# A change to a kernel

A Trainium2 kernel in raw Bass. Each change is traced through the code before it is run; then its result is given, and at the end why.

## The inputs

From the reference program:

~~~python
kernel_name = 'mk_seq_postln_d2_jaxref_r8_47fc44'
~~~

The reference program's inputs, by name, type and shape:

~~~text
L0_attn_hidden_states: float32 [4, 256, 256]
L0_attn_Wq: float32 [3072, 256]
L0_attn_Wk: float32 [3072, 256]
L0_attn_Wv: float32 [2048, 256]
L0_attn_Wo: float32 [256, 2048]
L0_ffn_W1: float32 [1024, 256]
L0_ffn_W2: float32 [256, 1024]
L0_ffn_W3: float32 [1024, 256]
L1_attn_norm1_w: float32 [256]
L1_attn_wq: float32 [256, 128]
L1_attn_wk: float32 [256, 128]
L1_attn_wv: float32 [256, 256]
L1_attn_w_ig: float32 [256, 8]
L1_attn_b_ig: float32 [8]
L1_attn_w_fg: float32 [256, 8]
L1_attn_b_fg: float32 [8]
L1_attn_w_og: float32 [256, 256]
L1_attn_mh_w: float32 [256]
L1_attn_w_out: float32 [256, 256]
L1_attn_norm2_w: float32 [256]
L1_attn_w_gate: float32 [256, 1024]
L1_attn_w_up: float32 [256, 1024]
L1_attn_w_down: float32 [1024, 256]
L1_ffn_w_gate: int8 [256, 1024]
L1_ffn_w_up: int8 [256, 1024]
L1_ffn_w_down: int8 [1024, 256]
L1_ffn_s_gate: float32 [1024]
L1_ffn_s_up: float32 [1024]
L1_ffn_s_down: float32 [256]
~~~

## The kernel

This version passes the check below. Parts that the changes do not touch are left out, as marked.

~~~python
import math
import numpy as np
import concourse.bass as bass
from concourse import mybir
from contextlib import ExitStack
F32 = mybir.dt.float32
F32R = mybir.dt.float32r
I8 = mybir.dt.int8
ACT = mybir.ActivationFunctionType
ALU = mybir.AluOpType
AX = mybir.AxisListType
P = 128
B, S, D = 4, 256, 256
# ... lines 14 to 22 left out
RING = 5
# ... lines 24 to 27 left out
def attention(nc, keep, x_tok, x_T, w_att, w_ffn0, w2_raw, rope, ident_d, had_d):
# ... lines 29 to 31 left out
    both = keep["both"] = ExitStack()
# ... lines 33 to 36 left out
    with ExitStack() as ctx:
# ... lines 38 to 54 left out
        raw = sb("raw", [P, RING, PIECE], F32)
# ... lines 56 to 85 left out
        raw_in = [sem(f"raw_in{i}") for i in range(RING)]
# ... lines 87 to 159 left out
        def _(sp):
# ... lines 161 to 188 left out
            def load_second(i):
                sp.wait_ge(w_split, i + 1)
                sp.wait_ge(raw_in[i], 16)
                sp.dma_start(raw[:, i, :], w_att[0, :, RING + i, :]).then_inc(raw_in[i], 16)
# ... lines 193 to 211 left out
            def emit(s, k, g):
                last_group = k == 13 or k == 14
                pieces = FT if last_group else GP
                def load(i):
                    src = w_ffn0[:, i, :] if last_group else w_att[g + 1, :, i, :]
                    sp.dma_start(raw[:, i % RING, :], src).then_inc(raw_in[i % RING], 16)
                if k % 4 == 1:
                    for i in range(RING):
                        sp.wait_ge(w_split, GP * (g + 1) - RING + i + 1)
                        sp.wait_ge(raw_in[i], 32)
                        load(i)
                if k % 4 == 2:
                    for i in range(RING, pieces):
                        sp.wait_ge(w_split, GP * (g + 1) + i - RING + 1)
                        sp.wait_ge(raw_in[i % RING], 48)
# ... lines 227 to 241 left out
        def _(pe):
# ... lines 243 to 249 left out
            def project(out, p, toks):
                for c in range(2):
                    w = slice((2 * (p % 2) + c) * P, (2 * (p % 2) + c + 1) * P)
                    at = 2 * (p // 2)
                    last = three(out[:, c * S:(c + 1) * S], [(WBh[:, at + t, w], WBl[:, at + t, w]) for t in range(KT)],
                                 [(xTh[:, t, toks], xTl[:, t, toks]) for t in range(KT)])
                return last
            def rope_piece(s, k, p):
# ... lines 258 to 266 left out
                project(rope_bank(k, p), p, slice(b * S, b * S + S)).then_inc(rope_ready, 1)
# ... lines 268 to 285 left out
            def piece(s, k, p):
# ... lines 287 to 291 left out
                if p < 6:
                    last = project(out, p, slice(b * S, b * S + S))
# ... lines 294 to 461 left out
        def plan(text):
            return [(word[0], int(word[1:])) for word in text.split()]
# ... lines 464 to 466 left out
        def _(act):
# ... lines 468 to 494 left out
            def weight_piece(i, g, free):
                act.wait_ge(*free)
                act.wait_ge(raw_in[i % RING], 32 * g + 16 * (i // RING + 1))
                act.activation(weights(i, True), raw[:, i % RING, :], ACT.Copy).then_inc(w_hi, 1)
# ... lines 499 to 542 left out
            for what, i in START_ACT:
# ... lines 544 to 546 left out
                elif what == "w":
                    act.wait_ge(raw_in[i % RING], 16 * (i // RING + 1))
                    act.activation(weights(i, True), raw[:, i % RING, :], ACT.Copy).then_inc(w_hi, 1)
# ... lines 550 to 567 left out
        def _(dve):
# ... lines 569 to 664 left out
            for what, i in START_DVE:
# ... lines 666 to 669 left out
                elif what == "w":
                    dve.wait_ge(w_hi, i + 1)
                    dve.tensor_tensor(weights(i, False), raw[:, i % RING, :], weights(i, True).bitcast(F32),
# ... lines 673 to 692 left out
        def _(pool):
# ... lines 694 to 707 left out
            def split_piece(n, i):
                pool.wait_ge(w_hi, n + 1)
                pool.tensor_tensor(weights(i, False), raw[:, i % RING, :], weights(i, True).bitcast(F32),
# ... lines 711 to 796 left out
def layers(nc, keep, wl_d, wg_d, bg_d, cols_d, mask_d, wm_d, w8_d, sdown_d, out_d):
    xTh, xTl, WBh, WBl, xres, ident, stage, QKh, QKl = (
        keep[k] for k in ("xTh", "xTl", "WBh", "WBl", "xres", "ident", "stage", "QKh", "QKl"))
    with keep["both"], ExitStack() as ctx:
# ... lines 801 to 814 left out
        raw = sb("raw2", [P, RING, PIECE])
# ... lines 816 to 852 left out
        OUTS = pb("OUTS", (P, 2, 512))
        TB, X = keep["TB"], keep["X"]
        names = """wl_in wg_in small_in consts_set wg_hi wg_split wl_hi wl_split int8_in int8_done wm_hi wm_split
            ln_stats ln_aggr ln_var rstd_ready x_new ssq_ready ms_ready rms_ready xs_ready xs_copied
            xt_ready xt_hi xt_split x_added scaled stored
            bgs_ready qk_ready qk_hi qk_split vog_ready v_taken og_ready gates_ready gates_tanh sp_ready
            chain_step m_ready nm_ready m_out masked_rows rows_ready gcol_ready enm_ready
            st_ready e_ready c_ready pv_ready vt_ready back_ready taken abs_ready nn_ready n2_ready n2_squared sq_ready msq_ready hv_ready
            hsc_ready hs_ready ho_ready hoT_ready hoT_hi hoT_split wo_ready x1_ready x1_mid""".split()
        s_ = {n: sem("l_" + n) for n in names}
# ... lines 863 to 865 left out
        wm_in = [sem(f"l_wm_in{i}") for i in range(RING)]
# ... lines 867 to 909 left out
        def act_ssq(act, k, c):
            x_done, read = settle(act, (N_LN[1] if k == 1 else 0) + c + 1, N_T[k] + c)
            act.wait_ge(s_["x_new" if k == 1 else "x1_ready"], x_done)
            act.wait_ge(s_["xt_ready"], read)
            for t in range(TT):
                last = act.activation(xs[:, t, :], rms_src(k)[:, c, t, :], ACT.Square, accum_out=ssq[:, t:t + 1])
            last.then_inc(s_["ssq_ready"], 1)
# ... lines 917 to 929 left out
        def pe_T(pe, k, c):
            n = N_T[k] + c
            if k in N_RMS:
                pe.wait_ge(s_["xs_ready"], N_RMS[k] + c + 1)
            elif k == 3:
                pe.wait_ge(s_["xs_copied"], c + 1)
            else:
                pe.wait_ge(s_["x_new"], N_LN[k] + c + 1)
            if not (isinstance(n, int) and n == 0):
                pe.wait_ge(s_["xt_split"], n)
            for f in range(KT):
                for t in range(TT):
                    src = xs[:, t, f * P:(f + 1) * P] if k else res_v[:, c, t, f * P:(f + 1) * P]
                    last = pe.transpose(TB[:, f * S + t * P:f * S + (t + 1) * P], src, ident[:, :])
            last.then_inc(s_["xt_ready"], 1)
# ... lines 945 to 997 left out
        def ffn_pe(pe, kind, first_hook=None, second_hook=None):
# ... lines 999 to 1052 left out
            def hook(k, c, ht):
                if k == 0 and ht == 4:
                    pe_T(pe, 0, B - 2)
                if ht == t_step(kind, k):
                    pe_T(pe, k, c)
# ... lines 1058 to 1064 left out
        def ffn_act(act, kind, first_hook=None, second_hook=None):
# ... lines 1066 to 1081 left out
            def hook(k, c, ht):
                if k == 0 and ht == 5:
                    act_hi(act, 0, B - 2)
                if ht == 3 and k in N_RMS:
                    act_ssq(act, k, c)
# ... lines 1087 to 1110 left out
                u, y = UG[ht % 4][:, S:2 * S], gb[:, ht % 2, 0:S]
                if kind == 2:
                    dve.scalar_tensor_tensor(y, u, cols[:, C_SU + ht:C_SU + ht + 1], ga[:, ht % 2, 0:S],
                                             ALU.mult, ALU.mult).then_inc(q["gated"], 1)
                else:
                    dve.tensor_tensor(y, u, ga[:, ht % 2, 0:S], ALU.mult).then_inc(q["gated"], 1)
            def lo(c, ht):
                dve.wait_ge(q["f_hi"], FT * c + ht + 1)
                dve.tensor_tensor(fl[:, ht, :], gb[:, ht % 2, 0:S], fh[:, ht, :].bitcast(F32),
                                  ALU.subtract).then_inc(q["f_lo"], 1)
            def step(c, ht, first):
                gate(c, ht, first)
                if ht:
                    lo(c, ht - 1)
                elif not first:
                    lo(c - 1, FT - 1)
            chunks(dve, kind, step, lambda k, c, ht: dve_hook(dve, kind, k, c, ht), first_hook, second_hook)
            lo(B - 1, FT - 1)
        PAIRS = HM // 2
        def stack(c, i):
            return WI[:, 3 * c + i, :]
        heads_v = OUTS[:, :, :].rearrange("p t (h n) -> p t h n", h=HM)[:, :, :, 0:DH + 1]
        gate_sums = [bank[0:2 * 32, i * S:(i + 1) * S] for bank in (X[:, :], OUTS[:, 1, :]) for i in range(2)]
        hraw_v = hraw[:, :, :].rearrange("p t (h n) -> p t h n", h=HM)
        def mlp_place(i, hi):
            if i < FT:
                return (WBh if hi else WBl)[:, i, :]
            at = slice(2 * (i - FT), 2 * (i - FT) + 2)
            return (WDh if hi else WDl)[:, at, :].rearrange("p a d -> p (a d)")
        KIND_OF = {1: 0, 3: 1, 4: 2}
        def dve_hook(dve, kind, k, c, ht):
            late = kind == 2 and k == BEFORE[2]
            if k == 0 and ht == 1:
                dve_apply(dve, 0, B - 2)
            if k == 0 and ht == 5:
                dve_lo(dve, 0, B - 2)
            if ht == (0 if late else 2) and k in KIND_OF:
                add_out(dve, KIND_OF[k], c)
            if ht == (4 if late or k == 4 else 2) and k != 2:
                dve_stats(dve, k, c)
            if ht == (6 if late or k == 4 else 3) and k != 2:
                dve_apply(dve, k, c)
            if ht == 4 and k in N_RMS:
                dve_xs(dve, k, c)
            if k in N_T and t_step(kind, k) is not None and ht == t_step(kind, k) + 1:
                dve_lo(dve, k, c)
        def ffn_pool(pool, kind, extra=None):
            def one(k, c):
                if k != 2:
                    pool_ln(pool, k, c)
                if k in N_RMS:
                    pool_rms(pool, k, c)
            if kind:
                one(BEFORE[kind], B - 1)
            with pool.Fori(1, B) as c:
                one(AFTER[kind], c - 1)
                if extra:
                    extra(c)
        block = ctx.enter_context(nc.Block())
        @block.sync
        def _(sp):
            sp.dma_start(cols[:, :], cols_d).then_inc(s_["small_in"], 16)
            sp.dma_start(bg[:, :], bg_d).then_inc(s_["small_in"], 16)
            sp.dma_start(mask[:, :], mask_d).then_inc(s_["small_in"], 16)
            sp.dma_start(sdown[:, :], sdown_d.broadcast_to([P, D])).then_inc(s_["small_in"], 16)
            sp.dma_start(stage1[:, 0:2 * KT * WIDE], wg_d).then_inc(s_["wg_in"], 16)
            sp.dma_start(raw[:, :, :], wl_d).then_inc(s_["wl_in"], 16)
            for i in range(RING):
                sp.wait_ge(s_["wl_split"], i + 1)
                sp.dma_start(raw[:, i, :], wm_d[:, i, :]).then_inc(wm_in[i], 16)
            def m_first(quarter):
                at = slice(2 * quarter, 2 * quarter + 2)
                sp.dma_start(A[0][:, at, :], scr_m[0:1, at, :].broadcast_to([P, 2, S + P])).then_inc(quarter_in[quarter], 16)
            def m_rows(c, half):
                at = slice(4 * half, 4 * half + 4)
                if c > 1:
                    sp.wait_ge(s_["e_ready"], HM * (c - 2) + 4 * half + 4)
                sp.dma_start(A[c % 2][:, at, :], scr_m[c:c + 1, at, :].broadcast_to([P, 4, S + P])).then_inc(a_half[c % 2][half], 16)
            def more(lo_, hi_):
                for i in range(lo_, hi_):
# ... lines 1191 to 1197 stand in the diff
            sp.dma_start(out_rows[:, S:S + P], M[:, P:S]).then_inc(s_["m_out"], 16)
# ... lines 1199 to 1205 stand in the diff
            sp.wait_ge(s_["wm_split"], 12)
            sp.dma_start(raw8_words, w8_d).then_inc(s_["int8_in"], 16)
            with sp.Fori(0, B - 1) as c:
                sp.wait_ge(s_["x_new"], N_LN[4] + c + 1)
                sp.dma_start(out_d.rearrange("(c t p) d -> c p t d", p=P, t=TT)[c], res_v[:, c, :, :]).then_inc(s_["stored"], 16)
            for t in range(TT):
                sp.wait_ge(s_["x_new"], N_LN[4] + B + t)
                sp.dma_start(out_d.rearrange("(c t p) d -> c p t d", p=P, t=TT)[B - 1, :, t, :],
                             res_v[:, B - 1, t, :]).then_inc(s_["stored"], 16)
            sp.wait_ge(s_["stored"], 16 * (B + 1))
        @block.tensor
        def _(pe):
            ffn_pe(pe, 0)
            def six(out, lhs, rhs):
                for t in range(KT):
                    pe.matmul(out, lhs[t][0], rhs[t][0], start=(t == 0), stop=False)
                    pe.matmul(out, lhs[t][0], rhs[t][1], start=False, stop=False)
                    last = pe.matmul(out, lhs[t][1], rhs[t][0], start=False, stop=(t == KT - 1))
                return last
            def x_parts(c):
                return [(xh_v[:, t, c, :], xl_v[:, t, c, :]) for t in range(KT)]
            def project_gates(c, n=1):
                pe.wait_ge(s_["xt_split"], N_T[1] + c + n)
# ... lines 1229 to 1234 stand in the diff
                        last = pe.matmul(out, w[:, t, :], x[:, t, c:c + n, :], start=(t == 0 and i == 0),
                                         stop=(t == KT - 1 and i == 2))
                last.then_inc(s_["gates_ready"], 1)
            def project_part(c, i, which=range(2)):
                if c == 0:
                    pe.wait_ge(s_["wl_split"], LP - 1)
                else:
                    pe.wait_ge(s_["qk_split"], 2 * c - 1 + i)
                for n in which:
                    w = slice((2 * i + n) * P, (2 * i + n + 1) * P)
                    last = six(UG[i][:, n * S:(n + 1) * S], [(WLh[:, t, w], WLl[:, t, w]) for t in range(KT)],
                               x_parts(c))
                if which[-1] == 1:
                    last.then_inc(s_["qk_ready"], 1)
            def project_vog(c, t):
                if c:
                    pe.wait_ge(s_["og_ready"], 2 * (c - 1) + t + 1)
                rows = slice(t * P, (t + 1) * P)
                six(UG[2 + t][:, :], [(xh_v[:, f, c, rows], xl_v[:, f, c, rows]) for f in range(KT)],
                    [(WLh[:, 2 + f, :], WLl[:, 2 + f, :]) for f in range(KT)]).then_inc(s_["vog_ready"], 1)
            def project(c):
                project_part(c, 0)
                project_part(c, 1)
                project_vog(c, 0)
                project_vog(c, 1)
            def rows_T():
                pe.wait_ge(s_["nm_ready"], 1)
                for i, row in enumerate((gr, nm)):
                    for t in range(TT):
                        at = (2 * i + t) * P
                        last = pe.transpose(X[:, at:at + P], row[:, t * P:(t + 1) * P], ident[:, :])
                last.then_inc(s_["rows_ready"], 1)
            def scores(c, h):
                r, n = slice(32 * (h % 4), 32 * (h % 4) + 32), (h // 4) * S
                if h == 0:
                    pe.wait_ge(s_["qk_split"], 2 * B if c == 0 else 2 * (c + 1))
                if c or h >= 2:
                    pe.wait_ge(s_["c_ready"], HM * c + h - 1)
                bank = UG[h % 2]
                for keys, q, out in ((n, slice(n, n + S), bank[:, 0:S]), (n + P, slice(n + P, n + S), bank[:, S:S + P])):
                    pe.matmul(out, stack(c, 1)[r, keys:keys + P], stack(c, 0)[r, q], start=True, stop=False)
                    last = pe.matmul(out, stack(c, 2)[r, keys:keys + P], stack(c, 0)[r, q], start=False, stop=True)
                last.then_inc(s_["st_ready"], 1)
            def values(c, pair):
                two = (2 * pair, 2 * pair + 1)
                pe.wait_ge(s_["c_ready"], HM * c + 2 * pair + 2)
                if c == 0 and pair == 0:
                    pe.wait_ge(s_["og_ready"], TT * B)
                if c or pair >= 2:
                    pe.wait_ge(s_["vt_ready"], HM // 2 * c + pair - 1)
                w = [weight_buf[(HM * c + h) % 4] for h in two]
                out = [UG[2 + pair % 2][i * 64:i * 64 + DH + 1, 0:S] for i in range(2)]
                for i, h in enumerate(two):
                    pe.matmul(out[i][:, 0:P], V1[:, c, 0, h, :], w[i][:, 0:P], start=True, stop=True)
                for i, h in enumerate(two):
                    pe.matmul(out[i][:, P:S], V1[:, c, 0, h, :], w[i][:, P:S], start=True, stop=False)
                for i, h in enumerate(two):
                    pe.matmul(out[i][:, P:S], V1[:, c, 1, h, :], w[i][:, S:S + P], start=False,
                              stop=True).then_inc(s_["pv_ready"], 1)
            def back(c, pair):
                pe.wait_ge(s_["vt_ready"], HM // 2 * c + pair + 1)
                if c and pair == 0:
                    pe.wait_ge(s_["taken"], c)
                for t in range(TT):
                    last = pe.transpose(OUTS[:, t, pair * P:pair * P + PAIR], gt[0:PAIR, pair % 2, t * P:(t + 1) * P],
                                        ident[0:PAIR, 0:PAIR])
                last.then_inc(s_["back_ready"], 1)
            def heads_T(c):
                pe.wait_ge(s_["ho_ready"], c + 1)
                if c:
                    pe.wait_ge(s_["x1_ready"], c)
                else:
                    pe.wait_ge(s_["enm_ready"], 1)
                for f in range(KT):
                    for t in range(TT):
                        last = pe.transpose(X[:, f * S + t * P:f * S + (t + 1) * P], ho[:, t, f * P:(f + 1) * P],
                                            ident[:, :])
                last.then_inc(s_["hoT_ready"], 1)
            def project_out(c):
                pe.wait_ge(s_["hoT_split"], c + 1)
                if c == 0:
                    pe.wait_ge(s_["wl_split"], LP)
                for t in range(TT):
                    rows = slice(t * P, (t + 1) * P)
                    last = six(X[:, t * D:(t + 1) * D], [(hTh[:, f, rows], hTl[:, f, rows]) for f in range(KT)],
                               [(WLh[:, 4, f * D:(f + 1) * D], WLl[:, 4, f * D:(f + 1) * D]) for f in range(KT)])
                last.then_inc(s_["wo_ready"], 1)
            def keep_busy(n):
                for _ in range(n):
                    pe.matmul(TB[:, :], WLh[:, 1, 0:P], WLh[:, 2, :], start=True, stop=True)
            def heads(c):
                if c == 0:
                    scores(0, 0)
                    scores(0, 1)
                    keep_busy(4)
                for pair in range(PAIRS):
                    if pair + 1 < PAIRS:
                        scores(c, 2 * pair + 2)
                        scores(c, 2 * pair + 3)
                    elif c + 1 < B:
                        scores(c + 1, 0)
                        scores(c + 1, 1)
                    if pair == 2 and c >= 2:
                        project_out(c - 2)
                    if (c, pair) in ((2, 0), (2, 1), (3, 0)):
                        keep_busy(1)
                    values(c, pair)
                    if pair:
                        back(c, pair - 1)
                    elif c:
                        back(c - 1, PAIRS - 1)
                    if pair == 0 and c >= 2:
# ... lines 1347 to 1363 stand in the diff
            rows_T()
            project(3)
            for c in range(B):
                heads(c)
            def finish_heads(k, c, ht):
                if ht == 0:
                    back(3, PAIRS - 1)
                if ht == 1:
                    heads_T(2)
                    pe_T(pe, 2, 1)
                if ht == 2:
                    project_out(2)
                if ht == 5:
                    heads_T(3)
                if ht == 6:
                    pe_T(pe, 2, 2)
                if ht == 7:
                    project_out(3)
            def finish_last(ht):
                if ht == 2:
                    pe_T(pe, 2, 3)
            ffn_pe(pe, 1, finish_heads, finish_last)
            def turn_last(ht):
                if ht == 0:
                    pe_T(pe, 3, 3)
            ffn_pe(pe, 2, None, turn_last)
        @block.scalar
        def _(act):
            ffn_act(act, 0)
            act.wait_ge(s_["wg_in"], 16)
            act.activation(WG_parts[0], wg_f, ACT.Copy).then_inc(s_["wg_hi"], 1)
            act.wait_ge(s_["small_in"], 16 * 4)
            act.activation(nn[:, 0:1], cols[:, C_LO:C_LO + 1], ACT.Exp)
            def evac_q(c):
                act.wait_ge(s_["qk_ready"], 2 * c + 1)
                if c:
                    act.wait_ge(s_["qk_split"], 2 * c - 1)
                act.activation(q_hi, UG[0][:, :], ACT.Copy).then_inc(s_["qk_hi"], 1)
            def evac_k(c):
                act.wait_ge(s_["qk_ready"], 2 * c + 2)
                act.activation(stack(c, 1), UG[1][:, :], ACT.Copy,
                               scale=cols[:, C_SIGN:C_SIGN + 1]).then_inc(s_["qk_hi"], 1)
            def evac_og(c):
                for t in range(TT):
                    act.wait_ge(s_["v_taken"], 2 * c + t + 1)
                    act.activation(og_v[:, c, t, :], UG[2 + t][:, D:2 * D], ACT.Tanh, scale=0.5).then_inc(s_["og_ready"], 1)
            def gates_tanh(c):
                act.wait_ge(s_["gates_ready"], max(c, 1))
                if c == 0:
                    act.wait_ge(s_["bgs_ready"], 1)
                for n in range(2):
                    at = slice(32 * n, 32 * n + 32)
                    last = act.activation(gt[32 * c:32 * c + 32, n, :], gate_sums[c][at, :], ACT.Tanh, scale=1.0 / CAP,
                                          bias=bgs[at, n:n + 1])
                last.then_inc(s_["gates_tanh"], 1)
            def gates_exp():
                act.wait_ge(s_["gates_tanh"], B)
                act.activation(gt[:, 1, :], gt[:, 1, :], ACT.Exp, scale=-CAP).then_inc(s_["gates_tanh"], 1)
            def gates_log():
                act.wait_ge(s_["gates_tanh"], B + 1)
                act.activation(gt[:, 1, :], gt[:, 1, :], ACT.Ln, bias=1.0).then_inc(s_["sp_ready"], 1)
            def exp_nm():
                act.wait_ge(s_["gcol_ready"], 1)
                act.activation(enm[:, :, :], X[:, S:2 * S].rearrange("p (t h) -> p t h", t=TT),
                               ACT.Exp).then_inc(s_["enm_ready"], 1)
            def decay(c, h):
                if h % 2 == 0:
                    act.wait_ge(s_["masked_rows"], HM // 2 * c + h // 2 + 1)
                if c or h >= 4:
                    act.wait_ge(s_["c_ready"], HM * c + h - 3)
                e, a, at = decay_buf[(HM * c + h) % 4], A[c % 2], 32 * c + h
                act.activation(e[:, 0:S], a[:, h, 0:S], ACT.Exp, scale=-1.0, bias=gcol[:, 0, at:at + 1])
                act.activation(e[:, S:S + P], a[:, h, S:S + P], ACT.Exp, scale=-1.0,
                               bias=gcol[:, 1, at:at + 1]).then_inc(s_["e_ready"], 1)
            def take_pair(c, pair):
                act.wait_ge(s_["pv_ready"], HM * c + 2 * pair + 2)
                if c or pair >= 2:
                    act.wait_ge(s_["back_ready"], HM // 2 * c + pair - 1)
                act.activation(gt[0:PAIR, pair % 2, :], UG[2 + pair % 2][0:PAIR, 0:S], ACT.Copy).then_inc(s_["vt_ready"], 1)
            def take(c):
                act.wait_ge(s_["back_ready"], HM // 2 * (c + 1))
                if c:
                    act.wait_ge(s_["ho_ready"], c)
                act.activation(hraw_v, heads_v, ACT.Copy).then_inc(s_["taken"], 1)
            def squares(c):
                act.wait_ge(s_["taken"], c + 1)
                if c:
                    act.wait_ge(s_["hoT_ready"], c)
                for t in range(TT):
                    last = act.activation(ho[:, t, :].rearrange("p (h n) -> p h n", h=HM),
                                          hraw_v[:, t, :, 0:DH], ACT.Square, scale=math.sqrt(4.0 / DH))
                last.then_inc(s_["sq_ready"], 1)
            def hoT(c):
                act.wait_ge(s_["hoT_ready"], c + 1)
                if c:
                    act.wait_ge(s_["wo_ready"], c)
                for f in range(KT):
                    last = act.activation(hTh[:, f, :], X[:, f * S:(f + 1) * S], ACT.Copy,
                                          scale=cols[:, C_MH + f:C_MH + f + 1])
                last.then_inc(s_["hoT_hi"], 1)
            def mlp_hi(lo_, hi_):
                for i in range(lo_, hi_):
                    act.wait_ge(wm_in[i % RING], 16 * (i // RING + 1))
# ... lines 1467 to 1498 stand in the diff
            decay(0, 1)
            evac_og(3)
            decay(0, 2)
            decay(0, 3)
            for c in range(B):
                for pair in range(PAIRS):
                    if pair:
                        take_pair(c, pair - 1)
                    elif c:
                        take_pair(c - 1, PAIRS - 1)
                    if pair == 1 and c:
                        take(c - 1)
                    if pair == 1 and c >= 2:
                        hoT(c - 2)
                    if pair == 1 and c:
                        squares(c - 1)
                    for u in (HM * c + 2 * pair + 4, HM * c + 2 * pair + 5):
                        if u < HM * B:
                            decay(u // HM, u % HM)
                    if pair == 2 and c >= 3:
                        act_hi(act, 2, c - 3)
                    if pair == 3 and c >= 2:
                        act_ssq(act, 2, c - 2)
            take_pair(3, PAIRS - 1)
            def finish_heads(k, c, ht):
                if ht == 0:
                    take(3)
                    hoT(2)
                    squares(3)
                if ht == 2:
                    act_hi(act, 2, 1)
                if ht == 4:
                    act_ssq(act, 2, 2)
                if ht == 6:
                    hoT(3)
                if ht == 7:
                    act_hi(act, 2, 2)
            def finish_last(ht):
                if ht == 0:
                    act_ssq(act, 2, 3)
                if ht == 3:
                    act_hi(act, 2, 3)
            ffn_act(act, 1, finish_heads, finish_last)
            def round_last(ht):
                if ht == 1:
                    act_hi(act, 3, 3)
            ffn_act(act, 2, None, round_last)
        @block.vector
        def _(dve):
            dve.wait_ge(keep["out_ready"], SLOTS)
            for t, bank in enumerate((X, TB)):
                dve.tensor_tensor(res_v[:, B - 1, t, :], bank[:, 0:D], res_v[:, B - 1, t, :], ALU.add)\
                    .then_inc(keep["acc_done"], 1)
            dve.wait_ge(keep["acc_done"], SLOTS - 1 + TT)
            dve.memset(ones[:, :], 1.0).then_inc(s_["consts_set"], 1)
            dve.memset(mhalf[:, :], -0.5).then_inc(s_["consts_set"], 1)
            dve.memset(V1[:, :, :, :, DH:DH + 1], 1.0).then_inc(s_["consts_set"], 1)
            dve_stats(dve, 0, B - 2)
            ffn_dve(dve, 0)
            dve.wait_ge(s_["wg_hi"], 1)
            dve.tensor_tensor(WG_parts[1], wg_f, WG_parts[0].bitcast(F32), ALU.subtract).then_inc(s_["wg_split"], 1)
            dve.wait_ge(s_["small_in"], 64)
            dve.tensor_scalar(bgs[:, :], bg[:, :], 1.0 / CAP, None, ALU.mult).then_inc(s_["bgs_ready"], 1)
            def chain():
                dve.wait_ge(s_["sp_ready"], 1)
                dve.wait_ge(s_["consts_set"], 3)
                dve.tensor_tensor_scan(cumS[:, :], ones[:, :], gt[:, 1, :], 0.0, ALU.mult, ALU.add).then_inc(s_["chain_step"], 1)
                dve.wait_ge(s_["chain_step"], 1)
                dve.scalar_tensor_tensor(gr[:, :], gt[:, 0, :], CAP, cumS[:, :], ALU.mult, ALU.add).then_inc(s_["chain_step"], 1)
                dve.wait_ge(s_["chain_step"], 2)
                dve.tensor_tensor_scan(M[:, :], ones[:, :], gr[:, :], -BIG, ALU.mult, ALU.max).then_inc(s_["m_ready"], 1)
                dve.wait_ge(s_["m_ready"], 1)
                dve.tensor_tensor(nm[:, :], cumS[:, :], M[:, :], ALU.subtract).then_inc(s_["nm_ready"], 1)
            def split_q(c):
                dve.wait_ge(s_["qk_hi"], 2 * c + 1)
                dve.scalar_tensor_tensor(stack(c, 0), UG[0][:, :], cols[:, C_LO:C_LO + 1], q_hi.bitcast(F32),
                                         ALU.mult, ALU.subtract).then_inc(s_["qk_split"], 1)
            def split_k(c):
                dve.wait_ge(s_["qk_hi"], 2 * c + 2)
                dve.scalar_tensor_tensor(stack(c, 2), UG[1][:, :], cols[:, C_SIGN:C_SIGN + 1],
                                         stack(c, 1).bitcast(F32), ALU.mult, ALU.subtract).then_inc(s_["qk_split"], 1)
            def take_v(c, t):
                dve.wait_ge(s_["vog_ready"], 2 * c + t + 1)
                dve.tensor_copy(V1[:, c, t, :, 0:DH], UG[2 + t][:, 0:D].rearrange("p (h n) -> p h n", h=HM))\
                    .then_inc(s_["v_taken"], 1)
            def split(c):
                split_q(c)
                split_k(c)
                for t in range(TT):
                    take_v(c, t)
            def mask_rows(c, quarter):
                if c == 0:
                    dve.wait_ge(quarter_in[quarter], 16)
                else:
                    dve.wait_ge(a_half[c % 2][quarter // 2], 16 if c == 1 else 32)
                a = A[c % 2][:, 2 * quarter:2 * quarter + 2, :].rearrange("p h (b n) -> p h b n", n=P)[:, :, 0:3:2, :]
                m = mask[:, :].rearrange("p (a b n) -> p a b n", a=1, b=1).broadcast_to([P, 2, 2, P])
                dve.tensor_tensor(a, a, m, ALU.add).then_inc(s_["masked_rows"], 1)
            def weigh(c, h):
                dve.wait_ge(s_["st_ready"], HM * c + h + 1)
                dve.wait_ge(s_["e_ready"], HM * c + h + 1)
                u = HM * c + h
                if u >= 4:
                    dve.wait_ge(s_["pv_ready"], u - 3)
                dve.scalar_tensor_tensor(weight_buf[u % 4], UG[h % 2][:, 0:384], 1.0 / math.sqrt(DQ), decay_buf[u % 4],
                                         ALU.mult, ALU.mult).then_inc(s_["c_ready"], 1)
            def head_sums(c):
                dve.wait_ge(s_["taken"], c + 1)
                if c == 0:
                    dve.wait_ge(s_["enm_ready"], 1)
                if c:
                    dve.wait_ge(s_["n2_ready"], c)
                nn_v, sums = nn[:, :].rearrange("p (t h) -> p t h", t=TT), hraw_v[:, :, :, DH]
                dve.scalar_tensor_tensor(nn_v, sums, -1.0, enm[:, :, 32 * c:32 * c + HM], ALU.mult,
                                         ALU.max).then_inc(s_["abs_ready"], 1)
                dve.wait_ge(s_["abs_ready"], c + 1)
                dve.scalar_tensor_tensor(nn_v, sums, 1.0, nn_v, ALU.mult, ALU.max).then_inc(s_["nn_ready"], 1)
                dve.wait_ge(s_["sq_ready"], c + 1)
                if c:
                    dve.wait_ge(s_["hv_ready"], c)
                dve.tensor_reduce(msq[:, :].rearrange("p (t h) -> p t h", t=TT),
                                  ho[:, :, :].rearrange("p t (h n) -> p t h n", h=HM), axis=AX.X,
                                  op=ALU.add).then_inc(s_["msq_ready"], 1)
            def norm_b(c):
                dve.wait_ge(s_["hsc_ready"], c + 1)
                for t in range(TT):
                    sc = hsc[:, t * HM:(t + 1) * HM].rearrange("p (h n) -> p h n", n=1).broadcast_to([P, HM, DH])
                    last = dve.tensor_tensor(ho[:, t, :].rearrange("p (h n) -> p h n", h=HM), hraw_v[:, t, :, 0:DH], sc,
                                             ALU.mult)
                last.then_inc(s_["hs_ready"], 1)
                dve.wait_ge(s_["hs_ready"], c + 1)
                dve.wait_ge(s_["og_ready"], 2 * c + 2)
                dve.scalar_tensor_tensor(ho[:, :, :], og_v[:, c, :, :], 1.0, ho[:, :, :], ALU.add,
                                         ALU.mult).then_inc(s_["ho_ready"], 1)
            def hoT(c):
                dve.wait_ge(s_["hoT_hi"], c + 1)
                for f in range(KT):
                    last = dve.scalar_tensor_tensor(hTl[:, f, :], X[:, f * S:(f + 1) * S], cols[:, C_MH + f:C_MH + f + 1],
                                                    hTh[:, f, :].bitcast(F32), ALU.mult, ALU.subtract)
                last.then_inc(s_["hoT_split"], 1)
            def add_heads(c):
                dve.wait_ge(s_["wo_ready"], c + 1)
                dve.tensor_tensor(x1_v[:, c, :, :], X[:, :].rearrange("p (t d) -> p t d", t=TT), res_v[:, c, :, :],
# ... lines 1642 to 1653 stand in the diff
            split(2)
            dve.wait_ge(s_["rows_ready"], 1)
            dve.tensor_copy(gcol[:, :, :], X[:, 0:S].rearrange("p (t h) -> p t h", t=TT)).then_inc(s_["gcol_ready"], 1)
            split_q(3)
            mask_rows(0, 0)
            split_k(3)
            mask_rows(0, 1)
            take_v(3, 0)
            take_v(3, 1)
            for c in range(B):
                for pair in range(PAIRS):
                    weigh(c, 2 * pair)
                    weigh(c, 2 * pair + 1)
                    if c == 0 and pair == 0:
                        mask_rows(0, 2)
                        mask_rows(0, 3)
                    if pair == 0 and c >= 2:
                        norm_b(c - 2)
                    if pair == 1 and c >= 3:
                        dve_xs(dve, 2, c - 3)
                    if pair == 2 and c >= 2:
                        hoT(c - 2)
                    if pair == 2 and c:
                        head_sums(c - 1)
                    if pair == 3 and c >= 3:
                        dve_lo(dve, 2, c - 3)
                    if pair == 3 and c >= 2:
                        add_heads(c - 2)
                    if c == 0 and pair in (1, 2):
                        mask_rows(1, pair - 1)
                    if c == 0 and pair == 3:
                        mask_rows(1, 2)
                        mask_rows(1, 3)
                    if c in (1, 2):
                        mask_rows(c + 1, pair)
            def finish_heads(k, c, ht):
                if ht == 0:
                    hoT(2)
                if ht == 1:
                    head_sums(3)
                if ht == 2:
                    dve_lo(dve, 2, 1)
                if ht == 3:
                    add_heads(2)
                if ht == 4:
                    norm_b(3)
                if ht == 5:
                    dve_xs(dve, 2, 2)
                if ht == 6:
                    hoT(3)
                if ht == 7:
                    dve_lo(dve, 2, 2)
                    add_heads(3)
            def finish_last(ht):
                if ht == 1:
                    dve_xs(dve, 2, 3)
                if ht == 3:
                    dve_lo(dve, 2, 3)
            norm_b(2)
            dve_xs(dve, 2, 1)
            ffn_dve(dve, 1, finish_heads, finish_last)
            def split_last(ht):
                if ht == 1:
                    dve_lo(dve, 3, 3)
            ffn_dve(dve, 2, None, split_last)
            dve.wait_ge(ffn_sems[2]["down"], FT * B)
            dve.wait_ge(s_["x_added"], N_ADD[4] + B - 1)
            l = N_LN[4] + B - 1
            sums = 2 * l
            for t in range(TT):
                dve.tensor_tensor(xs[:, t, :], OUTS[:, t, 0:D], sdown[:, :], ALU.mult).then_inc(s_["scaled"], 1)
                dve.wait_ge(s_["scaled"], B + t)
                dve.tensor_tensor(res_v[:, B - 1, t, :], xs[:, t, :], res_v[:, B - 1, t, :], ALU.add)\
                    .then_inc(s_["x_added"], 1)
                dve.wait_ge(s_["x_added"], N_ADD[4] + B + t)
                dve.bn_stats(stats[:, t, :], res_v[:, B - 1, t, :]).then_inc(s_["ln_stats"], 1)
                dve.wait_ge(s_["ln_stats"], sums + t + 1)
                dve.bn_aggr(mv[:, t, :], stats[:, t, :]).then_inc(s_["ln_aggr"], 1)
            for t in range(TT):
                dve.wait_ge(s_["rstd_ready"], l + t + 1)
# ... lines 1734 to 1736 left out
        def _(pool):
# ... lines 1738 to 1768 left out
            def split_mlp(lo_, hi_):
                for i in range(lo_, hi_):
                    pool.wait_ge(s_["wm_hi"], i + 1)
                    pool.tensor_tensor(mlp_place(i, False), raw[:, i % RING, :], mlp_place(i, True).bitcast(F32),
# ... lines 1773 to 1817 left out
        both = np.stack([gate.reshape(D, FT, P), up.reshape(D, FT, P)], 2)
# ... lines 1819 to 1879 left out
~~~

## The check

Each version is built for the chip and then run in the instruction-level simulator with its race detector on. The run must end, and the outputs must be finite and agree with the reference within bounds. A version can fail by a data race, a semaphore race, a deadlock, NaN or inf, wrong values, a read of memory that it has not written, or a refusal by the build. The simulator fills memory that was never written with NaN and refuses most reads of bytes that still belong to an earlier tile.

## Change 1, to the kernel above

~~~diff
--- before.py
+++ after.py
@@ -1191,7 +1191,7 @@
                     sp.wait_ge(s_["wm_split"], i - RING + 1)
                     sp.wait_ge(wm_in[i % RING], 16 * (i // RING))
                     sp.dma_start(raw[:, i % RING, :], wm_d[:, i, :]).then_inc(wm_in[i % RING], 16)
-            more(RING, 9)
+            more(RING, 12)
             sp.wait_ge(s_["m_ready"], 1)
             out_rows = scr_m.rearrange("c h n -> (c h) n")
             sp.dma_start(out_rows[:, 0:S], M[:, :]).then_inc(s_["m_out"], 16)
@@ -1199,7 +1199,6 @@
             sp.wait_ge(s_["m_out"], 32)
             for quarter in range(4):
                 m_first(quarter)
-            more(9, 12)
             for c in range(1, B):
                 for half in range(2):
                     m_rows(c, half)
@@ -1229,6 +1228,8 @@
                 if c == 0:
                     pe.wait_ge(s_["wg_split"], 1)
                     pe.wait_ge(s_["x_added"], N_ADD[3])
+                if c == B - 1:
+                    pe.wait_ge(s_["gates_tanh"], B - 1)
                 out = X[0:2 * 32, :] if n == 2 else gate_sums[c]
                 for t in range(KT):
                     for i, (w, x) in enumerate(((WGh, xh_v), (WGh, xl_v), (WGl, xh_v))):
@@ -1347,17 +1348,13 @@
                         heads_T(c - 2)
                     if pair == 1 and c >= 3:
                         pe_T(pe, 2, c - 3)
-            project_part(0, 0)
-            project_part(0, 1)
+            project(0)
             project_gates(0, 2)
-            project_vog(0, 0)
+            pe_T(pe, 1, B - 1)
             project_gates(2)
-            project_vog(0, 1)
-            pe_T(pe, 1, B - 1)
             project_part(1, 0)
-            project_part(1, 1, range(1))
+            project_part(1, 1)
             project_gates(3)
-            project_part(1, 1, range(1, 2))
             project_vog(1, 0)
             project_vog(1, 1)
             project(2)
@@ -1467,32 +1464,31 @@
                     if i == 0:
                         act.wait_ge(ffn_sems[0]["down"], FT * B)
                     act.activation(mlp_place(i, True), raw[:, i % RING, :], ACT.Copy).then_inc(s_["wm_hi"], 1)
-            mlp_hi(0, 2)
+            mlp_hi(0, 5)
+            act_ssq(act, 1, 3)
             evac_q(0)
-            mlp_hi(2, 3)
             evac_k(0)
-            mlp_hi(3, 4)
-            act_ssq(act, 1, 3)
-            for c in range(3):
-                gates_tanh(c)
+            gates_tanh(0)
             act_hi(act, 1, 3)
+            gates_tanh(1)
             evac_og(0)
+            gates_tanh(2)
             evac_q(1)
-            mlp_hi(4, 5)
+            mlp_hi(5, 6)
+            evac_k(1)
+            mlp_hi(6, 7)
             gates_tanh(3)
             gates_exp()
-            evac_k(1)
             gates_log()
-            mlp_hi(5, 6)
+            mlp_hi(7, 8)
             evac_og(1)
+            mlp_hi(8, 9)
             evac_q(2)
-            mlp_hi(6, 7)
+            mlp_hi(9, 10)
             evac_k(2)
-            mlp_hi(7, 9)
+            mlp_hi(10, 12)
             evac_og(2)
-            mlp_hi(9, 10)
             exp_nm()
-            mlp_hi(10, 12)
             evac_q(3)
             evac_k(3)
             decay(0, 0)
@@ -1642,12 +1638,9 @@
                                   ALU.add).then_inc(s_["x1_ready"], 1)
             add_out(dve, 0, 3)
             dve_stats(dve, 1, 3)
-            split_q(0)
             dve_apply(dve, 1, 3)
-            split_k(0)
             dve_xs(dve, 1, 3)
-            take_v(0, 0)
-            take_v(0, 1)
+            split(0)
             dve_lo(dve, 1, 3)
             split(1)
             chain()
~~~

### Trace

1. Hunks in order.
   - SP: `more(RING, 9)` becomes `more(RING, 12)` ahead of the `m_ready` wait, and `more(9, 12)` after `m_first` goes. Touches `raw`, `wm_in`, `wm_split`, `m_out`.
   - PE `project_gates`: a new `gates_tanh >= B - 1` wait at c = 3. Touches the `OUTS[:, 1, :]` bank.
   - PE order: `project(0)`, gates(0,2), `pe_T(1,3)`, gates(2), both parts of chunk 1, gates(3). Touches UG[0..3], X, TB, OUTS.
   - ACT order: `mlp_hi(0, 5)` and `act_ssq(1,3)` first, the tanh calls spread out, the other MLP pieces moved earlier.
   - DVE order: apply and xs of (1,3) come before a whole `split(0)`.

2. SP loads. For i = 5 the waits are `wm_split >= 1` and `wm_in[0] >= 16`; for i = 8, 4 and 16; for i = 11, `wm_split >= 7` and `wm_in[1] >= 32`. Each reload of a `raw` slot follows Pool's split of the piece it replaces (piece 6 for i = 11). That split waits on `wm_hi`, so ACT's read of the slot is also over. The second load on `wm_in[1]` must reach 32 before the third is issued, so one DMA is in flight per semaphore. The Trainium skill's DMA page warns that two DMAs sharing a semaphore can fill each other's count; here the waits exclude that.

3. Can SP now block on `wm_split >= 7` while that count depends on `m_ready`? ACT issues pieces 0 to 6 by `mlp_hi(6, 7)`, ahead of `gates_tanh(3)`, and so ahead of `gates_log` and the chain producing `m_ready`. Pieces 5 and 6 need loads behind `wm_split` 1 and 2 only. Pieces 7 to 11 need splits 3 to 7. Along these lines the dependence goes forward only. Pool's call order is left out; `split_mlp` itself waits only on `wm_hi`.

4. `mlp_hi(0, 5)` before `act_ssq(1,3)`. Piece 4 needs `wm_in[4] >= 16`, whose load waits `wl_split >= 5`. The passing order needed `wl_split` 4 at this point and 5 later. The code raising `wl_split` is left out, so whether its fifth increment could sit behind `pool_rms(1,3)` cannot be read. No printed line makes it depend on `ssq_ready`. Pieces 0 to 4 wait on no `wm_split`, and the first waits `ffn_sems[0]["down"] >= FT * B`, protecting the old WBh contents.

5. PE `project(0)` before `project_gates(0, 2)`. The latter holds `x_added >= N_ADD[3]`, formerly ahead of `project_vog(0, 0)`. Can UG[2] or UG[3] be overwritten while FFN 0 still reads them? FFN slots ht = 6 and 7 of the last chunk use those banks. DVE reads `UG[ht % 4][:, S:2 * S]` with the other factor from `ga`, then increments `gated`; `lo` follows `f_hi`, and the down products consume `fh` and `fl`. PE issues those down products inside `ffn_pe(pe, 0)`, before `project(0)`, though their wait lines are left out. With products of ht = 7 depending on the gated value, the last UG reads precede `project_vog`. `x_added` instead protects OUTS, which `project_vog` does not write.

6. Inputs of `project(0)`: part(0,0) waits `wl_split >= LP - 1`; with LP = 5 (the five ring pieces) that is 4, covering WLh pieces 0 to 3, vog's 2 and 3 included. Is `xh_v` chunk 0 complete? The FFN hook ran `pe_T(1,2)`, which waits `xt_split >= N_T[1] + 2`, so chunks 0 and 1 are split. That closes.

7. `project_gates(0, 2)` writes X[0:64, :] once, after the `x_added` wait. `pe_T(1,3)` then writes TB after `xs_ready` and `xt_split >= N_T[1] + 3`, so TB's previous readers are done. `project_gates(2)` writes half 0 of OUTS bank 1, its OUTS readers covered by `x_added`.

8. OUTS bank 1: gates(3) writes half 1 while `gates_tanh(2)` reads half 0. Do they meet? The PSUM page of the Trainium skill says access by two engines to one bank and quadrant collides even at disjoint columns. Formerly `act_hi(1,3)` followed tanh(2), and gates(3) waits the resulting `xt_split`. Now `act_hi` precedes tanh(2), so that path is lost. The added wait demands `gates_tanh >= 3`; ACT raises it once per tanh call, in order, so 3 means tanh(2) has completed. Its start flag also clears bits only after half 0 has been finished and read. Closed.

9. Does that wait form a cycle? tanh(2) needs `gates_ready >= 2`, from gates(2), already issued by PE. Ahead of it ACT has `evac_og(0)`, needing `v_taken` 1 and 2. DVE raises these in `split(0)`, fed by vog(0,0) and vog(0,1), both earlier on PE, and by `qk_hi` 1 and 2 from evac_q(0) and evac_k(0), both earlier on ACT. No cycle.

10. DVE against ACT at chunk 3. `dve_apply` follows `dve_stats`; `act_ssq` waits `x_new`; `dve_xs` needs the rms result (Pool lines left out); `pe_T(1,3)` waits `xs_ready`. ACT reaches `act_ssq` without waiting for any `qk_ready`. After xs, DVE runs split(0), and `dve_lo(1,3)` follows ACT's `act_hi(1,3)`. Before `act_hi`, ACT needs `gates_ready >= 1`, which PE gives before `pe_T`. Everything moves.

11. Chunk 1. part(1,0) waits `qk_split >= 1` and part(1,1) `>= 2`, so both readers of UG[0] and UG[1] are finished. The full `range(2)` ends at 1, so one `qk_ready` increment remains per part, total 4. evac_q(1) waits `qk_ready >= 3` and `qk_split >= 1`, which frees `q_hi`. gates(3) waits `xt_split >= N_T[1] + 4`, raised by dve_lo before split(1).

12. tanh(0) and tanh(1) wait `gates_ready >= 1`, given by the double-width projection. The next X write, `rows_T`, waits `nm_ready`, behind all four tanh calls. vog(1,t) waits `og_ready >= t + 1`, so UG[2] and UG[3] are drained. DVE's `chain` needs gates_log; ACT reaches that through evac_k(1) and tanh(3), none waiting on the chain. Then evac_og(1) waits `v_taken` 3 and 4, which split(1) gives before the chain.

13. Middle and tail. project(2) waits `qk_split` 3 and 4 and `og_ready` 3 and 4. `exp_nm` waits `gcol_ready`, after split(2) and `rows_T`; ACT has evac_k(2) and evac_og(2) before it. `mlp_hi(10, 12)` now precedes evac_og(2), and needs only SP loads 10 and 11, issued before `m_ready` is awaited. `mask_rows(0, ...)` receives `m_first` later in wall time at worst. ACT reads of WG and writes into `mlp_place` beyond piece 4 would matter only if WG shared WB; that placement is left out and the names give no overlap.

14. Forecast: no fault is found in the printed lines. The riskiest new access is gates(3) beside tanh(2) in one OUTS bank, closed by `pe.wait_ge(s_["gates_tanh"], B - 1)`. The remaining doubt is Pool's unseen order behind `wl_split` and `wm_split`. A pass is the likelier result.

Verdict before the run: it passes the check (chance of passing: 83 in 100).

### Result

The version passed the check. It also gave the right result on a Trainium2 chip.

## Why change 1 passed

A near version failed with a data race:

~~~text
PsumBankConflict: PSUM bank conflict (core 0): PE WRITE(OUTS) and the earlier Activation READ(OUTS) both use PSUM bank 7, partitions 0-31, and nothing orders them: the earlier instruction is Activation instruction #671 and engine PE is only synchronized with Activation instructions through #666.
Prior Instruction I-6703 : ACT Activation wait:S[l_gates_ready]>=2 out=[dt.float32@gt_set+32768:[[512, 32], [1, 256]]] in=[dt.float32@OUTS_set+512:[[1024, 32], [1, 256]], dt.float32@bgs_set:[[2, 32], [1, 1]], 0.06666666666666667, 0] func=ActivationFunctionType.Tanh 
[cut]
~~~

From that version to this one:

~~~diff
--- before.py
+++ after.py
@@ -1229,4 +1229,6 @@
                     pe.wait_ge(s_["wg_split"], 1)
                     pe.wait_ge(s_["x_added"], N_ADD[3])
+                if c == B - 1:
+                    pe.wait_ge(s_["gates_tanh"], B - 1)
                 out = X[0:2 * 32, :] if n == 2 else gate_sums[c]
                 for t in range(KT):
~~~

The place most easily broken is one PSUM bank: `project_gates(3)` writes the second half of `OUTS[:, 1, :]` while, but for the added wait, `gates_tanh(2)` may still read the first half. Both use partitions 0 to 63.

In the older kernel `act_hi(act, 1, 3)` came after all three early tanh calls. PE's wait on `xt_split` for chunk 3 in `project_gates(3)` therefore implied that tanh(2) had finished. The change puts `act_hi` straight after `gates_tanh(0)`, so that wait no longer reaches tanh(2).

The near version lacks only the two added lines, and its message gives a PE write to `OUTS` against an earlier Activation read; the printed part does not name the matmul, but the two lines guard `project_gates(3)` alone. The earlier access is the Activation read at `OUTS_set+512`, `Tanh`, with `l_gates_ready]>=2`; that is tanh(2). PE is synchronized only through #666 and the read is #671. One tanh(1) pair and one `evac_og(0)` pair fit between them, so #666 is likely the end of `act_hi`.

`pe.wait_ge(s_["gates_tanh"], B - 1)` waits for 3. ACT increments once per call in order, so 3 means tanh(2) is complete. It adds no cycle: tanh(2) needs `gates_ready` 2, given by `project_gates(2)`, which PE issues earlier.

The deciding rule, from the message and the PSUM page: two engines on one bank and quadrant need an ordering, even at disjoint columns.

The trace in hindsight. The forecast was right. Step 8 decided it: it found the lost `xt_split` path, the shared OUTS bank and the added wait, and step 9 showed that the wait closes no cycle. The near version's message confirms step 8's pair.

No step's conclusion proved false. One sentence of step 13 is wrong in its details: the printed matmuls that read `WGh` and `WGl` are PE's, in `project_gates`, not ACT's, and `mlp_place` puts the pieces from `FT` on into `WDh` and `WDl`, so an overlap of WG with WB is not the only one that would matter.

Steps 3 and 4 rested on Pool's unprinted order behind `wm_split` and on the unprinted raising of `wl_split`. Step 6 relied on the unprinted `t_step`, step 5 on the FFN's unprinted waits, and step 13 on a guess that the MLP pieces and WG do not overlap. The pass shows no deadlock or race there in the simulator, and the chip run gave the right result.

To carry over. When an evacuation is reordered on ACT, check whether a PE write into the same PSUM bank was ordered only through a later ACT instruction's chain. If that instruction now comes earlier, look for a direct wait on the evacuation's own semaphore, at the count that includes it.
